# A change to a kernel

A Trainium2 kernel in raw Bass. Each change is traced through the code before it is run; then its result is given, and at the end why.

## The inputs

From the reference program:

~~~python
kernel_name = 'mk_decoder_preln_d4_seqx_r8_79ee2e'
~~~

The reference program's inputs, by name, type and shape:

~~~text
x: float32 [16, 128, 256]
ctx_1024: float32 [16, 128, 128]
fside_BxSx2_0: float32 [16, 128, 2]
mask_BxS2_bf1: bool [16, 128]
L0_attn_q_w: float32 [256, 256]
L0_attn_q_b: float32 [256]
L0_attn_k_w: float32 [256, 256]
L0_attn_k_b: float32 [256]
L0_attn_v_w: float32 [256, 256]
L0_attn_v_b: float32 [256]
L0_attn_o_w: float32 [256, 256]
L0_attn_o_b: float32 [256]
L0_xattn_Wq: float32 [256, 256]
L0_xattn_Wkv: float32 [128, 512]
L0_xattn_Wout: float32 [256, 256]
L0_xattn_bout: float32 [256]
L0_ffn_lut: float32 [16]
L0_ffn_gate_idx: int32 [688, 256]
L0_ffn_up_idx: int32 [688, 256]
L0_ffn_down_idx: int32 [256, 688]
L1_attn_Wq: float32 [256, 256]
L1_attn_bq: float32 [256]
L1_attn_Wk: float32 [256, 64]
L1_attn_bk: float32 [64]
L1_attn_Wv: float32 [256, 64]
L1_attn_bv: float32 [64]
L1_attn_Wo: float32 [64, 256]
L1_attn_bo: float32 [256]
L1_xattn_Wq: float32 [256, 2048]
L1_xattn_Wk: float32 [128, 1024]
L1_xattn_Wv: float32 [128, 1024]
L1_xattn_Wo: float32 [2048, 256]
L1_ffn_router_w: float32 [32, 256]
L1_ffn_e_bias: float32 [32]
L1_ffn_W_gate: float32 [32, 256, 128]
L1_ffn_W_up: float32 [32, 256, 128]
L1_ffn_W_down: float32 [32, 128, 256]
L1_ffn_shared_gate: float32 [256, 256]
L1_ffn_shared_up: float32 [256, 256]
L1_ffn_shared_down: float32 [256, 256]
L2_attn_Wq: float32 [256, 256]
L2_attn_bq: float32 [256]
L2_attn_Wk: float32 [64, 256]
L2_attn_bk: float32 [64]
L2_attn_Wv: float32 [64, 256]
L2_attn_bv: float32 [64]
L2_attn_Wo: float32 [256, 256]
L2_attn_bo: float32 [256]
L2_attn_q_gain: float32 [16]
L2_xattn_Wq: float32 [256, 256]
L2_xattn_bq: float32 [256]
L2_xattn_Wk: float32 [128, 256]
L2_xattn_bk: float32 [256]
L2_xattn_Wv: float32 [128, 256]
L2_xattn_bv: float32 [256]
L2_xattn_Wkv_dca: float32 [128, 512]
L2_xattn_bkv_dca: float32 [512]
L2_xattn_qn_w: float32 [16]
L2_xattn_qn_b: float32 [16]
L2_xattn_kn_w: float32 [16]
L2_xattn_kn_b: float32 [16]
L2_xattn_kn_dca_w: float32 [16]
L2_xattn_kn_dca_b: float32 [16]
L2_xattn_Wo: float32 [256, 256]
L2_xattn_bo: float32 [256]
L2_ffn_w_router: float32 [256, 8]
L2_ffn_w1: float32 [8, 256, 176]
L2_ffn_w2: float32 [8, 176, 256]
L2_ffn_w3: float32 [8, 256, 176]
L2_ffn_ws1: float32 [256, 352]
L2_ffn_ws2: float32 [352, 256]
L2_ffn_ws3: float32 [256, 352]
L3_attn_w_qkv: float32 [6144, 256]
L3_attn_w_out: float32 [256, 2048]
L3_xattn_Wq: float32 [256, 2048]
L3_xattn_Wk: float32 [128, 2048]
L3_xattn_Wv: float32 [128, 2048]
L3_xattn_Wo: float32 [2048, 256]
L3_xattn_gq: float32 [128]
L3_xattn_gk: float32 [128]
L3_ffn_router_weight: float32 [16, 256]
L3_ffn_e_bias: float32 [16]
L3_ffn_w_up: float32 [16, 256, 128]
L3_ffn_w_down: float32 [16, 128, 256]
L3_ffn_shared_up: float32 [256, 512]
L3_ffn_shared_down: float32 [512, 256]
~~~

## The kernel

This version passes the check below. Parts that the changes do not touch are left out, as marked.

~~~python
from contextlib import ExitStack
import numpy as np
import concourse.bass as bass
from concourse import mybir
ALU = mybir.AluOpType
ACT = mybir.ActivationFunctionType
AX = mybir.AxisListType
F32 = mybir.dt.float32
BF16 = mybir.dt.bfloat16
F16 = mybir.dt.float16
I32 = mybir.dt.int32
P = 128
NB = 16
D = 256
# ... lines 15 to 63 left out
        self.bank = [ctx.enter_context(nc.psum_tensor(f"bank{i}", [P, 512], F32)) for i in range(8)]
# ... lines 65 to 108 left out
def load_constants(nc, core, x_in, ident_in, blank, first, to_split=()):
    core.ident_in = nc.alloc_semaphore("ident_in")
    core.x_in = [nc.alloc_semaphore(f"x_in{g}") for g in range(NG)]
# ... lines 112 to 114 left out
    core.load_rows = load_rows
# ... lines 116 to 173 left out
def ffn_layer(nc, core, name, w_in, w_down, width, act, router=None, per=1, split_ahead=()):
# ... lines 175 to 1105 left out
    def __init__(self, nc, core, L, bank, halves=False):
        self.nc, self.core, self.bank, self.halves = nc, core, bank, halves
# ... lines 1108 to 1167 left out
def wide_attention_layer(nc, core, name, weights, kv_heads, prep, scale, ctxT=None,
# ... lines 1169 to 1174 left out
    with Layer(nc, name) as L:
        sb, sem = L.sb, L.sem
        b_q, b_k, b_v, b_s, b_p, b_o, b_y, b_t = core.bank
# ... lines 1178 to 1219 left out
        with nc.Block() as block:
# ... lines 1221 to 1243 left out
            def _(pe):
# ... lines 1245 to 1286 left out
                def heads_out(it):
# ... lines 1288 to 1291 left out
                    for j in range(HC):
                        at = P * (j * KC // HC)
                        last = nc.tensor.matmul(b_o[:, P * j:P * j + P], v[c][:, at:at + P],
                                                pT[:, P * j:P * j + P], start=True, stop=True)
                    last.then_inc(o_made, 1)
                def scores(it):
# ... lines 1298 to 1301 left out
                    if mask is not None:
                        if c == 0:
                            pe.wait_ge(mask_set, b + 1)
                        nc.tensor.matmul(b_s[:, :], one_row[:, :], mrow_b[u][:, :, :].rearrange(
                            "p h k -> p (h k)"), start=True, stop=False)
                    for j in range(HC):
                        at = P * (j * KC // HC)
                        last = nc.tensor.matmul(b_s[:, P * j:P * j + P], qT[c % 2][:, P * j:P * j + P],
# ... lines 1310 to 1405 left out
            def _(dve):
# ... lines 1407 to 1426 left out
                def keep_o(it):
                    b, u, c, f = it
                    dve.wait_ge(o_hi, f + 1)
                    nc.vector.tensor_tensor(oT[c % 2][1][:, :], b_o[:, :], oT[c % 2][0][:, :], ALU.subtract
                                            ).then_inc(oT_kept, 1)
                def less_max(it):
                    b, u, c, f = it
                    dve.wait_ge(s_made, nth(f))
                    nc.vector.tensor_reduce(smax[:, :], heads(b_s[:, :]), AX.X, ALU.max)
                    dve.drain()
                    nc.vector.tensor_tensor(heads(dif[c % 2][:, :]), heads(b_s[:, :]),
# ... lines 1438 to 1498 left out
            def _(act):
# ... lines 1500 to 1508 left out
                def keep_o(it):
                    b, u, c, f = it
                    act.wait_ge(o_made, nth(f))
                    nc.scalar.copy(oT[c % 2][0][:, :], b_o[:, :]).then_inc(o_hi, 1)
# ... lines 1513 to 1637 left out
        for _, shape in parts:
            starts.append(starts[-1] + shape[0] * shape[1])
        self.raw = [lambda c, w, at=at: arena[:, at + c:at + c + w] for at in starts[:-1]]
def context_attention_layer(nc, core, name, weights, kind, ctx, ctxT, tables=None, mask=None):
# ... lines 1642 to 1657 left out
        _, _, o_raw, v_raw = weights.raw
# ... lines 1659 to 1674 left out
    with Layer(nc, name) as L:
        sb, sem = L.sb, L.sem
        b_q, b_s, b_o, b_y, b_t, b_k = core.bank[0:6]
# ... lines 1678 to 1721 left out
        with nc.Block() as block:
# ... lines 1723 to 1742 left out
            def _(pe):
# ... lines 1744 to 1770 left out
                def scores(it):
                    b, u, c_, f = it
                    pe.wait_ge(q_lo, f + 1)
                    if merged:
# ... lines 1775 to 1778 left out
                        nc.tensor.matmul(b_s[:, :], one_row[:, :], mrow_b[u][:, :, :].rearrange("p h k -> p (h k)"),
# ... lines 1780 to 1783 left out
                    for j in range(HC):
                        for p, q in HALVES:
                            keys = cT16[u][q][:, :] if merged else kT[c_ % 2][q][:, P * j:P * j + P]
                            last = nc.tensor.matmul(b_s[:, P * j:P * j + P], qT[c_ % 2][p][:, P * j:P * j + P], keys,
# ... lines 1788 to 1818 left out
                def heads_out(it):
# ... lines 1820 to 1824 left out
                    for p, q in HALVES:
                        last = nc.tensor.matmul(b_o[:, :], c16[u][p][:, :], pT[c_ % 2][q][:, :],
# ... lines 1827 to 1885 left out
            def _(dve):
# ... lines 1887 to 1899 left out
                def keep_out(it):
                    b, u, c_, f = it
                    dve.wait_ge(o_hi, f + 1)
                    nc.vector.tensor_tensor(oT[c_ % 2][1][:, :], b_o[:, :], oT[c_ % 2][0][:, :], ALU.subtract
# ... lines 1904 to 1910 left out
                def less_max(it):
                    b, u, c_, f = it
                    dve.wait_ge(s_made, f + 1)
                    nc.vector.tensor_reduce(smax[:, :], heads(b_s[:, :]), AX.X, ALU.max)
                    dve.drain()
                    nc.vector.tensor_tensor(heads(dif[c_ % 2][:, :]), heads(b_s[:, :]),
# ... lines 1917 to 1923 left out
                def negated_max(it):
                    b, u, c_, f = it
                    dve.wait_ge(s_made, f + 1)
                    nc.vector.tensor_reduce(smax[:, :], heads(b_s[:, :]), AX.X, ALU.max)
# ... lines 1928 to 1970 left out
                def slot(b, u, c_):
                    proj, sc, ex, pr, ho, ou = (behind(b, u, c_, k, NC) for k in (K_PROJ, K_S, K_E, K_P, K_H, K_O))
                    ln = behind(b, u, c_, 0, NC)
                    summed = ou and ou[2] == 0 and not (isinstance(ou[0], int) and ou[0] == 0)
                    if merged:
# ... lines 1976 to 1981 left out
                        if summed:
# ... lines 1983 to 1987 left out
                    else:
# ... lines 1989 to 1995 left out
                        if summed:
# ... lines 1997 to 2014 left out
            def _(act):
# ... lines 2016 to 2021 left out
                def keep_out(it):
                    b, u, c_, f = it
                    act.wait_ge(o_made, f + 1)
                    nc.scalar.copy(oT[c_ % 2][0][:, :], b_o[:, :]).then_inc(o_hi, 1)
                def exponentials(it):
# ... lines 2027 to 2033 left out
                    for j in range(HC):
                        at = slice(P * j, P * j + P)
                        last = nc.scalar.activation(prob[c_ % 2][:, at], b_s[:, at], ACT.Exp,
# ... lines 2037 to 2182 left out
def small_attention_layer(nc, core, name, weights, loaded, kind, scale, tables, ctxT=None):
    HD = {"axial": 8}.get(kind, 16)
    H = {"axial": 32, "summed": 4}.get(kind, 16)
    SLOT = 4 * HD if kind == "axial" else 64
    R = 1 if kind == "summed" else 2
# ... lines 2188 to 2191 left out
    causal = kind in ("summed", "grouped")
# ... lines 2193 to 2200 left out
    F = H * HD
    NF = -(-F // P)
    FW = min(F, P)
# ... lines 2204 to 2210 left out
    LEAD = {"axial": 4, "summed": 5}.get(kind, 6)
# ... lines 2212 to 2227 left out
    with Layer(nc, name) as L:
# ... lines 2229 to 2237 left out
        b_s, b_st, b_t, b_a, b_kv, b_o = (core.bank[0:2], core.bank[2:4], core.bank[4], core.bank[5],
# ... lines 2239 to 2243 left out
        w16 = {n: [sb(f"w_{n}{i}", list(w.shape), F16) for i in range(2)] for n, w in wide_w.items()}
# ... lines 2245 to 2252 left out
        diagonal = [room([NTK, UB, P], F16) for _ in range(2)] if kind != "summed" else []
# ... lines 2254 to 2280 left out
        if kind == "summed":
            rot, pair = sb("rot", [P, D]), sb("pair", [P, 2, 4, 16])
        if kind == "grouped":
            rot, turnd = sb("rot", [P, 320]), sb("turnd", [P, 320])
        if split:
            rot, v_raw = sb("rot", [P, 512]), sb("v_raw", [P, D])
        if kind != "axial":
            raws = [sb(f"raw{u}", [P, 512 if split else 384]) for u in range(2)]
        if kind in ("grouped", "split"):
            n_rr = 20 if kind == "grouped" else 32
            ss, rr = sb("ss", [P, n_rr]), sb("rr", [P, n_rr])
        if split:
            mean = sb("mean", [P, 32])
        (tables_in, tables_ready, centred, w_hi, w_ready, zeroed) = (sem(n) for n in (
            "tables_in", "tables_ready", "centred", "w_hi", "w_ready", "zeroed"))
        (var_ready, rstd_ready, xn_ready, xn16_ready, xn_turned, xnT_kept, biased) = (sem(n) for n in (
            "var_ready", "rstd_ready", "xn_ready", "xn16_ready", "xn_turned", "xnT_kept", "biased"))
        (q_made, kv_made, q_read, k_read, v_kept, ss_ready, rr_ready, q_ready, k_ready, zq_ready, zk_ready) = (
            sem(n) for n in ("q_made", "kv_made", "q_read", "k_read", "v_kept", "ss_ready", "rr_ready",
                             "q_ready", "k_ready", "zq_ready", "zk_ready"))
        (q_turned, k_turned, qT_kept, kT_kept, s_made, found, m_ready, q2_turned, q2_kept, st_made, e_ready) = (
            sem(n) for n in ("q_turned", "k_turned", "qT_kept", "kT_kept", "s_made", "found", "m_ready",
                             "q2_turned", "q2_kept", "st_made", "e_ready"))
        (o_made, o_read, o_ready, o16_ready, o_turned, oT_kept, y_made, y_added) = (sem(n) for n in (
            "o_made", "o_read", "o_ready", "o16_ready", "o_turned", "oT_kept", "y_made", "y_added"))
        xn_hi, q_hi, k_hi, o_hi = (sem(n) for n in ("xn_hi", "q_hi", "k_hi", "o_hi"))
        c_in, c_split, cleared, q2_also = sem("c_in"), sem("c_split"), sem("cleared"), sem("q2_also")
        k_spread = [sem(f"k_spread{u}") for u in range(2)]
        with nc.Block() as block:
            @block.sync
            def _(sp):
                for n, (_, _, source) in tables.items():
                    ap = consts[n][tuple(slice(None) for _ in consts[n].shape)]
                    if len(consts[n].shape) == 3:
                        ap = ap.rearrange("p a b -> p (a b)")
                    for rows, src in source:
                        sp.dma_start(ap[rows, :], src).then_inc(tables_in, 16)
                if ctxT is not None:
                    sp.dma_start(cT[:, :, :], ctxT.rearrange("b p t -> p b t")).then_inc(c_in, 16)
                if kind != "summed":
                    sp.wait_ge(cleared, 1)
                    for b in range(NB):
                        sp.wait_ge(kT_kept, b + 1)
                        after(sp, s_made, UB * R * (b - 1))
                        for r in range(UB):
                            rows = slice(SLOT * r, SLOT * r + KS)
                            sp.dma_start(diagonal[b % 2][rows, :, r, :], kT[b % NK][rows, :, :]
                                         ).then_inc(k_spread[b % 2], 16)
            @block.tensor
            def _(pe):
                def turn_norm(b):
                    pe.wait_ge(xn16_ready, b + 1)
                    after(pe, y_added, b - AHEAD)
                    if ctxT is not None:
                        after(pe, q_read, b)
                    else:
                        after(pe, xnT_kept, b)
                    for i in range(2):
                        for k in range(KD):
                            at = P * (KD * i + k)
                            last = nc.tensor.transpose(a16[:, at:at + P], xn16[b % 2][:, i, P * k:P * k + P],
                                                       core.ident16[:, :])
                    last.then_inc(xn_turned, 1)
                def project(b):
                    if b == 0:
                        pe.wait_ge(w_ready, 1)
                    pe.wait_ge(xnT_kept, b + 1)
                    if ctxT is None:
                        after(pe, q_read, b)
                    for n, (i, j) in enumerate(HALVES):
                        for k in range(KD):
                            last = nc.tensor.matmul(b_q[:, 0:QW], xnT16[:, i, k, :], w16["q"][j][:, k, :],
                                                    start=(n + k == 0), stop=(n == 2 and k == KD - 1))
                    last.then_inc(q_made, 1)
                def project_ctx(b):
                    pe.wait_ge(c_split, b + 1)
                    after(pe, k_read, b)
                    if kind == "axial":
                        after(pe, v_kept, b)
                    for n, (i, j) in enumerate(HALVES):
                        for k in range(parts):
# ... lines 2362 to 2367 stand in the diff
                    after(pe, q2_kept, min(R * b - 2, GB))
                    if kind == "axial":
                        after(pe, q2_also, min(R * b - 2, GB))
                    z = zk[b % NZ][:, :, :].rearrange("p (t a) w -> p t (a w)", t=NTK)
                    for t in range(NTK):
                        last = nc.tensor.transpose(turned16[0:TW, P * t:P * t + P], z[:, t, :], core.ident16[:, :])
                    last.then_inc(k_turned, 1)
                def turn_q(b):
                    pe.wait_ge(zq_ready, b + 1)
                    pe.wait_ge(kT_kept, min(b + (1 if R == 2 else 2), NB))
                    after(pe, q2_kept, min(R * b - 1, GB))
                    if kind == "axial":
                        after(pe, q2_also, min(R * b - 1, GB))
                    z = zq[b % NZ][:, :, :].rearrange("p (t a) w -> p t (a w)", t=NT)
                    for t in range(NT):
                        last = nc.tensor.transpose(turned16[0:TW, P * t:P * t + P], z[:, t, :], core.ident16[:, :])
                    last.then_inc(q_turned, 1)
                def scores(g, u):
                    f, b, set_ = UB * g + u, g // R, g % R
                    if u == 0 and set_ == 0:
                        pe.wait_ge(qT_kept, b + 1)
                        if kind == "summed":
                            pe.wait_ge(kT_kept, b + 1)
                        else:
                            pe.wait_ge(k_spread[b % 2], 16 * UB * (b // 2 + 1))
                    after(pe, found, f - 1)
                    bank = b_s[f % 2]
                    if causal:
                        nc.tensor.matmul(bank[:, :], ident_b[:, :], mask_b[:, :, :].rearrange("p h k -> p (h k)"),
                                         start=True, stop=False)
                    for i in range(TU):
                        t, n = 4 * set_ + TU * u + i, UB * P
                        if kind == "summed":
                            left, right = qT[b % 2][0:KS, t, :], kT[b % NK][0:KS, t, :]
                        else:
                            left = qT[b % 2][:, t, :]
                            right = diagonal[b % 2][:, set_ if kind == "grouped" else t, :, :].rearrange(
                                "p r k -> p (r k)")
                        last = nc.tensor.matmul(bank[:, n * i:n * i + n], left, right, start=not causal,
                                                stop=not causal or i == TU - 1)
                    last.then_inc(s_made, 1)
                def turn_again(g):
                    b = g // R
                    pe.wait_ge(m_ready, g + 1)
                    after(pe, q2_kept, g)
                    after(pe, q2_also if kind == "axial" else q2_kept, g)
                    after(pe, qT_kept, min(NB, (g + 1) // R + 1))
                    after(pe, kT_kept, min(NB, (g + 2) // R + 1))
                    z = zq[b % NZ][:, :, :].rearrange("p (t a) w -> p t (a w)", t=NT)
                    for j in range(4):
                        last = nc.tensor.transpose(turned16[0:TW, P * j:P * j + P], z[:, 4 * (g % R) + j, :],
                                                   core.ident16[:, :])
                    last.then_inc(q2_turned, 1)
                def scores_by_key(g, u):
                    f, b = UB * g + u, g // R
                    if u == 0:
                        pe.wait_ge(q2_kept, g + 1)
                    after(pe, e_ready, f - 1)
                    bank = b_st[f % 2]
                    if kind == "axial" and u == 0:
                        pe.wait_ge(q2_also, g + 1)
                    if causal:
                        nc.tensor.matmul(bank[:, :], ident_b[:, :], maskT_b[:, :, :].rearrange("p h k -> p (h k)"),
                                         start=True, stop=False)
                    if kind == "grouped":
                        rows = slice(SLOT * u, SLOT * u + KX)
                        last = nc.tensor.matmul(bank[:, :], kT[b % NK][rows, g % R, :],
                                                q2T[g % 2][rows, :, :].rearrange("p j q -> p (j q)"),
                                                start=False, stop=True)
                    else:
                        for i in range(TU):
                            t, n = 4 * (g % R) + TU * u + i, UB * P
                            if kind == "summed":
                                left, right = kT[b % NK][0:KX, t, :], q2T[g % 2][0:KX, t, :]
                            else:
                                left = kT[b % NK][:, t, :]
                                right = q2X[g % 2][:, TU * u + i, :, :].rearrange("p r q -> p (r q)")
                            last = nc.tensor.matmul(bank[:, n * i:n * i + n], left, right, start=not causal,
                                                    stop=not causal or i == TU - 1)
                    last.then_inc(st_made, 1)
                def heads_out(g, u):
                    f, b = UB * g + u, g // R
                    if u == 0:
                        if g % R == 0:
                            pe.wait_ge(v_kept, b + 1)
                        if split:
                            after(pe, o_read, g)
                        elif g % R == 0:
                            after(pe, o_read, b)
                    pe.wait_ge(e_ready, f + 1)
                    for j in range(4):
                        h = head(g, u, j)
                        at = W * (h % (H // rounds))
                        hv = W * (h // 4 if kind == "grouped" else h)
                        last = nc.tensor.matmul(b_o[:, at:at + P], pT[f % 3][:, j, :], v_all[b % NV][:, hv:hv + P],
                                                start=True, stop=True)
                    last.then_inc(o_made, 1)
                def turn_out(b):
                    pe.wait_ge(o16_ready, b + 1)
                    after(pe, y_added, b)
                    pe.wait_ge(q_read if ctxT is not None else xnT_kept, min(b + AHEAD + 1, NB))
                    for i in range(2):
                        for k in range(NF):
                            at = P * (NF * i + k)
                            last = nc.tensor.transpose(a16[0:FW, at:at + P], o16[:, i, FW * k:FW * k + FW],
                                                       core.ident16[:, :])
                    last.then_inc(o_turned, 1)
                def project_out(b):
                    pe.wait_ge(oT_kept, b + 1)
                    for n, (i, j) in enumerate(HALVES):
                        for k in range(NF):
                            last = nc.tensor.matmul(b_a[:, 0:D], oT16[0:FW, i, k, :], w16["o"][j][0:FW, k, :],
                                                    start=(n + k == 0), stop=(n == 2 and k == NF - 1))
                    last.then_inc(y_made, 1)
                pe.wait_ge(tables_ready, 1)
                for s in STEPS:
                    new, back = block_of(s), block_of(s - 1)
                    pj, kt, tn, fin = project_of(s), split_of(s), turn_of(s), finish_of(s)
# ... lines 2486 to 2502 stand in the diff
                        if back is not None:
                            heads_out(back, u)
                        if new is not None and u + 2 < UB:
                            scores(new, u + 2)
                        if back is not None and u + 2 < UB:
                            scores_by_key(back, u + 2)
                    if new is not None:
                        turn_again(new)
                    if pj is not None:
                        project(pj)
                    if fin is not None:
                        project_out(fin)
            @block.vector
            def _(dve):
                for t in diagonal + (q2X if spread else []):
                    nc.vector.memset(t, 0.0)
                dve.drain().then_inc(cleared, 1)
                dve.wait_ge(tables_in, 16 * sum(len(t[2]) for t in tables.values()))
                if causal:
                    nc.vector.tensor_copy(ident_b[:, :], core.ident[:, :])
                    for to, n in ((mask_b, "causal"), (maskT_b, "causalT")):
                        nc.vector.tensor_copy(to[:, :, :], consts[n][:, :].unsqueeze(1).to_broadcast([P, 4, P]))
                if kind == "axial":
                    for i, angle in enumerate((sin_t, cos_t)):
                        a4 = angle[:, :, :].rearrange("p b (q h e) -> p b q h e", q=2, h=2)
                        for q in range(2):
                            for h in range(2):
                                for e in range(2):
                                    nc.vector.tensor_scalar(a4[:, :, q, h, e], consts["pos"][:, :, q],
                                                            FREQ[h], i * PI / 2, ALU.mult, ALU.add)
                        dve.drain()
                        nc.vector.tensor_scalar(turns[:, :, :], angle[:, :, :], 1 / (2 * PI), None, ALU.mult)
                        dve.drain()
                        nc.vector.tensor_copy(whole[:, :, :], turns[:, :, :])
                        dve.drain()
                        nc.vector.tensor_copy(turns[:, :, :], whole[:, :, :])
                        dve.drain()
                        nc.vector.scalar_tensor_tensor(angle[:, :, :], turns[:, :, :], -2 * PI, angle[:, :, :],
                                                       ALU.mult, ALU.add)
                        for op, bound, step in ((ALU.is_gt, PI, -2 * PI), (ALU.is_lt, -PI, 2 * PI)):
                            dve.drain()
                            nc.vector.tensor_scalar(turns[:, :, :], angle[:, :, :], bound, step, op, ALU.mult)
                            dve.drain()
                            nc.vector.tensor_tensor(angle[:, :, :], angle[:, :, :], turns[:, :, :], ALU.add)
                        dve.drain()
                        nc.vector.tensor_scalar(angle[:, :, :], angle[:, :, :], PI, -PI, ALU.min, ALU.max
                                                ).then_inc(angles_ready, 1)
                dve.wait_ge(loaded[0], loaded[1])
                if split:
                    by_head = lambda w: w.rearrange("p k (h d) -> p (k h) d", d=HD)
                    keys = weights["kv"].rearrange("p k (h a d) -> p (k h) a d", a=2, d=HD)[:, :, 0, :]
                    bias_k = consts["bias"][:, D:].rearrange("p (h a d) -> p h a d", a=2, d=HD)[:, :, 0, :]
                    bias_q = consts["bias"][:, 0:D].rearrange("p (h d) -> p h d", d=HD)
                    for n, w in ((32, by_head(weights["q"])), (32, keys), (16, bias_q), (16, bias_k)):
                        nc.vector.tensor_reduce(mean[:, 0:n], w, AX.X, ALU.add)
                        dve.drain()
                        nc.vector.tensor_scalar(mean[:, 0:n], mean[:, 0:n], 1.0 / HD, None, ALU.mult)
                        dve.drain()
                        nc.vector.tensor_tensor(w, w, mean[:, 0:n].unsqueeze(2).to_broadcast([P, n, HD]),
                                                ALU.subtract)
                        dve.drain()
                dve.drain().then_inc(centred, 1)
                for n, (key, w) in enumerate(wide_w.items()):
                    rows = w.shape[0]
                    dve.wait_ge(w_hi, n + 1)
                    nc.vector.scalar_tensor_tensor(w16[key][1][0:rows], w, W_SCALE, w16[key][0][0:rows],
                                                   ALU.mult, ALU.subtract)
                dve.drain().then_inc(w_ready, 1)
                if kind == "axial":
                    dve.wait_ge(angles_ready, 4)
                    nc.vector.tensor_scalar(sin_t[:, :, 0::2], sin_t[:, :, 0::2], -1.0 / W_SCALE, None, ALU.mult)
                    nc.vector.tensor_scalar(sin_t[:, :, 1::2], sin_t[:, :, 1::2], 1.0 / W_SCALE, None, ALU.mult)
                    nc.vector.tensor_scalar(cos_t[:, :, :], cos_t[:, :, :], 1.0 / W_SCALE, None, ALU.mult)
                dve.drain().then_inc(tables_ready, 1)
                def moments(b):
                    nc.vector.bn_stats(stats[:, :], core.x[:, b, :])
                    dve.drain()
                    nc.vector.bn_aggr(mv[:, :], stats[:, :])
                    dve.drain()
                    nc.vector.tensor_scalar(var[:, :], mv[:, 1:2], LN_EPS, None, ALU.add).then_inc(var_ready, 1)
# ... lines 2583 to 2607 left out
                def summed(b, stage):
# ... lines 2609 to 2720 left out
                prepare = {"axial": axial, "summed": summed, "grouped": grouped, "split": layered}[kind]
                def find_max(g, u):
                    f = UB * g + u
                    dve.wait_ge(s_made, f + 1)
                    s = b_s[f % 2][:, :].rearrange("p (h k) -> p h k", h=4)
# ... lines 2726 to 2734 left out
                def keep_out(g):
# ... lines 2736 to 2739 left out
                    o = b_o[:, 0:n * W].rearrange("p (h w) -> p h w", h=n)
# ... lines 2741 to 2769 left out
                for s in STEPS:
                    new, done = block_of(s), block_of(s - 2)
# ... lines 2772 to 2782 left out
                    for u in range(UB):
                        if new is not None:
                            find_max(new, u)
# ... lines 2786 to 2795 left out
                    if new is not None:
                        keep_max(new)
                    if new is not None and kind == "axial":
                        keep_also(new)
# ... lines 2800 to 2804 left out
            def _(act):
# ... lines 2806 to 2810 left out
                for key, w in wide_w.items():
                    nc.scalar.activation(w16[key][0][0:w.shape[0]], w, ACT.Copy, scale=W_SCALE).then_inc(w_hi, 1)
# ... lines 2813 to 2822 left out
                def keep_kT(b):
                    act.wait_ge(k_turned, b + 1)
                    after(act, st_made, UB * R * (b - NK + 1))
                    if kind != "summed" and b >= 2:
# ... lines 2827 to 2865 left out
                def keep_oT(b):
                    act.wait_ge(o_turned, b + 1)
                    after(act, y_made, b)
                    nc.scalar.copy(oT16[0:FW, :, :, :].rearrange("p i k t -> p (i k t)"), a16[0:FW, 0:2 * NF * P]
# ... lines 2870 to 2891 left out
                for s in STEPS:
                    new, back = block_of(s), block_of(s - 1)
# ... lines 2894 to 2920 left out
                    if new is not None:
                        keep_q2T(new)
# ... lines 2923 to 3009 left out
        self.nc, self.core = nc, core
# ... lines 3011 to 3081 left out
def linear_attention_layer(nc, core, name, weights, loaded, tables, look_up, fetch, later):
# ... lines 3083 to 3086 left out
    with Layer(nc, name) as L:
        sb, sem = L.sb, L.sem
        b_qk, b_v, b_x, b_t, b_kv, b_o, b_y, b_lut = core.bank
# ... lines 3090 to 3114 left out
        with nc.Block() as block:
# ... lines 3116 to 3132 left out
            def _(pe):
# ... lines 3134 to 3166 left out
                def outputs(b):
# ... lines 3168 to 3170 left out
                    for k in range(KD):
                        last = nc.tensor.matmul(b_o[:, KVW * k:KVW * k + KVW], qT[b % 2][:, k, :], kv[b % 2][:, k, :],
                                                start=True, stop=True)
                    last.then_inc(o_made, 1)
                def turn_out(b):
                    pe.wait_ge(o_kept, b + 1)
                    for k in range(KD):
                        last = nc.tensor.transpose(b_o[:, P * k:P * k + P], o_tok[b % 2][:, P * k:P * k + P],
# ... lines 3179 to 3187 left out
                for s in STEPS:
                    new, pj, kvs, out, fin = (at(s, lag) for lag in range(5))
# ... lines 3190 to 3201 left out
                    if new is not None:
                        turn(new)
# ... lines 3204 to 3208 left out
            def _(dve):
# ... lines 3210 to 3235 left out
                def keep_out(b):
                    dve.wait_ge(o_made, b + 1)
                    o = b_o[:, 0:KD * KVW].rearrange("p (k e) -> p k e", k=KD)
# ... lines 3239 to 3265 left out
                for s in STEPS:
                    new, pj, kvs, out, fin = (at(s, lag) for lag in (0, 1, 2, 3, 5))
                    if new is not None:
                        normalise(new)
# ... lines 3270 to 3286 left out
            def _(act):
# ... lines 3288 to 3304 left out
                def keep_out_turned(b):
                    act.wait_ge(o_turned, b + 1)
                    after(act, y_made, b - 1)
                    nc.scalar.copy(oT[b % 2][:, :, :].rearrange("p k t -> p (k t)"), b_o[:, 0:D]).then_inc(oT_kept, 1)
                decode.make_second_halves(act)
                for s in STEPS:
                    new, pj, kvs, out, fin = (at(s, lag) for lag in range(5))
# ... lines 3312 to 3319 left out
                    if new is not None:
                        keep_turned(new)
# ... lines 3322 to 3609 left out
def program(nc, a, out, layers):
    with ExitStack() as ctx:
        core = Core(nc, ctx, a)
# ... lines 3613 to 3630 left out
        small = {
# ... lines 3632 to 3634 left out
            "l1a": (dict(zip(("q", "o"), l1a_w)), l1a_in, "summed", 0.25, {
# ... lines 3636 to 3715 left out
~~~

## The check

Each version is built for the chip and then run in the instruction-level simulator with its race detector on. The run must end, and the outputs must be finite and agree with the reference within bounds. A version can fail by a data race, a semaphore race, a deadlock, NaN or inf, wrong values, a read of memory that it has not written, or a refusal by the build. The simulator fills memory that was never written with NaN and refuses most reads of bytes that still belong to an earlier tile.

## Change 1, to the kernel above

~~~diff
--- before.py
+++ after.py
@@ -2362,6 +2362,11 @@
                             last = nc.tensor.matmul(b_kv[:, :], c16[b % 2][:, k, i, :], w16["kv"][j][:, k, :],
                                                     start=(n + k == 0), stop=(n == 2 and k == parts - 1))
                     last.then_inc(kv_made, 1)
+                def keep_busy(n):
+                    if kind == "summed":
+                        for _ in range(n):
+                            nc.tensor.matmul(b_o[:, D:2 * D], w16["o"][0][0:FW, 0, 0:P], w16["o"][0][0:FW, 0, :],
+                                             start=True, stop=True)
                 def turn_k(b):
                     pe.wait_ge(zk_ready, b + 1)
                     after(pe, qT_kept, b if R == 2 else b - 1)
@@ -2486,17 +2491,20 @@
                     for u in range(min(2, UB)):
                         if new is not None:
                             scores(new, u)
+                    keep_busy(2)
                     for u in range(min(2, UB)):
                         if back is not None:
                             scores_by_key(back, u)
                     if kt is not None:
                         turn_k(kt)
+                    keep_busy(6)
                     if tn is not None:
                         turn_q(tn)
                     if pj is not None:
                         if ctxT is not None:
                             project_ctx(pj)
                         turn_norm(pj)
+                    keep_busy(6)
                     for u in range(UB):
                         if fin is not None and u == UB // 2:
                             turn_out(fin)
~~~

### Trace

1. The diff, hunk by hunk.
- Hunk 1 adds `keep_busy(n)` on the tensor queue. It acts only for kind "summed". It issues n matmuls into `b_o[:, D:2 * D]`, stationary `w16["o"][0][0:FW, 0, 0:P]`, moving `w16["o"][0][0:FW, 0, :]`, `start=True, stop=True`, with no wait and no increment.
- Hunk 2 calls `keep_busy(2)` after the first `scores`, `keep_busy(6)` after `turn_k`, and `keep_busy(6)` after `turn_norm`, in every step of `STEPS`.

2. Shapes for "summed". HD = 16, H = 4, so F = 64, NF = 1, FW = min(64, 128) = 64. D = 256. The output `b_o[:, 256:512]` is [128, 256] fp32, columns 256 to 511 of one 2 KiB bank of 512 fp32. The stationary operand is [64, 128], giving 128 output partitions. The moving operand is [64, 256] if the o weight has 256 columns; `project_out` multiplies `w16["o"][j][0:FW, k, :]` into `b_a[:, 0:D]`, so it has D = 256. Both are F16 in SBUF and start at partition 0. The operands are legal.

3. Is `w16["o"][0]` written before the first read? Scalar writes it with `then_inc(w_hi, 1)`; Vector waits `dve.wait_ge(w_hi, n + 1)` for each key, then `dve.drain().then_inc(w_ready, 1)`, and later `dve.drain().then_inc(tables_ready, 1)`. Tensor runs `pe.wait_ge(tables_ready, 1)` before the loop. Every w_hi increment is therefore behind the first `keep_busy`. The weights are not rewritten in the printed lines, so the reads are ordered.

4. Which bank is `b_o`? The unpacking is `b_s, b_st, b_t, b_a, b_kv, b_o = (core.bank[0:2], core.bank[2:4], core.bank[4], core.bank[5], ...`, with its tail left out. Banks 6 and 7 are what remain for `b_kv` and `b_o`. `b_q` is defined out of sight.

5. Who else touches `b_o`? `heads_out` writes `b_o[:, at:at + P]` with `at = W * (h % (H // rounds))`. For four heads, the last head starts at 3W and spans 128 columns. W is not printed; with HD = 16 plus a sum column it is likely small, and 3W + 128 remains below 256 for W up to 42. Vector's `keep_out` reads `b_o[:, 0:n * W]`, n heads. So columns are likely disjoint from 256 to 511: the data survive.

6. Does disjointness of columns suffice? The Trainium skill's page on PSUM says a tensor write and a Vector read of one bank and quadrant at once is a collision, at disjoint columns too, and guarding must be by bank. The new matmul covers all 128 partitions, hence all four quadrants, in the bank that `keep_out` reads.

7. Order of `keep_out` against `keep_busy`. The existing guard is in `heads_out`: `elif g % R == 0: after(pe, o_read, b)`, R = 1, reached at u == 0 of the next block. `keep_out` is Vector's, for `done = block_of(s - 2)`, while `heads_out(back)` works on block s - 1. Take s = 2: `heads_out` at step 1 handles block 0 and at its last u increments o_made. Tensor then goes through `turn_again`, `project`, `project_out`, and step 2's start: `scores`, then `keep_busy(2)`.

8. Vector at step 2 performs `keep_out(0)`, block s - 2, waiting on o_made and reading `b_o`. The wait `after(pe, o_read, 1)` comes only in `heads_out(1, 0)`, after all three `keep_busy` calls. So the question is whether any earlier tensor wait implies o_read >= 1.

9. `scores(2, 0)` waits `qT_kept`, `kT_kept` and `after(pe, found, f - 1)`: found relates to earlier find_max calls, of block 1, done in Vector's step 1, before `keep_out(0)` in step 2. `scores_by_key(1, u)` waits `q2_kept`, depending on m_ready of block 1, from `keep_max` in Vector step 1. `turn_k` waits `zk_ready`, `turn_q` `zq_ready`, `turn_norm` `xn16_ready`. These may be produced in Vector's step 2 among left-out lines, before or after `keep_out`; but the first `keep_busy(2)` precedes them. At that point every wait concerns Vector work of step 1 or earlier.

10. Could Vector read during the second or third group? Its step 2 has `find_max(2, u)` fed by `scores(2, u)`, just before the first group. Vector's exact place for `keep_out` is left out, but either it starts once o_made permits, near the first group, or it falls later, near groups two or three. No printed semaphore stands between the first `keep_busy` and that read in either direction.

11. The `has_written` bits: `start=True` clears them over the bank, yet `heads_out` matmuls are each `start=True, stop=True` and accumulate nothing. Values are not damaged. Nor do the additions wait on anything, so no deadlock arises.

12. Weighing: values, operands, initialisation and liveness close. The unordered tensor write against Vector's `keep_out` read in one bank does not close, and the race detector with bank conflicts is expected to report it. The remaining chance of passing rests on the detector judging by bytes alone.

Verdict before the run: it fails with a data race (chance of passing: 21 in 100).

### Result

The version failed with a data race.

~~~text
PsumBankConflict: PSUM bank conflict (core 0): DVE READ(bank7) and the earlier PE WRITE(bank7) both use PSUM bank 7, partitions 0-31, and nothing orders them: the earlier instruction is PE instruction #3194 and engine DVE is only synchronized with PE instructions through #3177.
Prior Instruction I-8659 :  PE Matmult out=[dt.float32@bank7_set+256:[[512, 128], [1, 256]]] in=[dt.float16@l1a_w_o0_set:[[256, 64], [1, 256]], dt.float16@l1a_w_o0_set:[[256, 64], [1, 128]]] start_tensor_calc=True stop_tensor_calc=True tile_size=(64, 128) tile_position=(0, 0) 
Current Instruction I-10020 : DVE Reciprocal wait:S[l1a_o_made]>=1 out=[dt.float32@l1a_orec_set:[[4, 128], [1, 4]]] in=[dt.float32@bank7_set+16:[[512, 128], [17, 4]]] 
~~~

## Trying a fix

Steps 7 and 8 found it. I-8659 (PE #3194) is a `keep_busy` matmul at `bank7_set+256`; I-10020 is the reciprocal in Vector's `keep_out`, ordered only through #3177 by `l1a_o_made` >= 1. The fillers need a bank whose reads PE has already waited for.

~~~diff
--- before.py
+++ after.py
@@ -2366,5 +2366,6 @@
                     if kind == "summed":
                         for _ in range(n):
-                            nc.tensor.matmul(b_o[:, D:2 * D], w16["o"][0][0:FW, 0, 0:P], w16["o"][0][0:FW, 0, :],
+                            spare = b_st[0 if back is None else (back + 1) % 2]
+                            nc.tensor.matmul(spare[:, D:2 * D], w16["o"][0][0:FW, 0, 0:P], w16["o"][0][0:FW, 0, :],
                                              start=True, stop=True)
                 def turn_k(b):
~~~

For "summed" `UB` is 1. The previous step's `heads_out` waited for `e_ready` past its own block, so the `b_st` bank that `scores_by_key(back, 0)` does not use is free throughout the step. Its next user starts with `start=True` over the whole bank, and `st_made` comes after the fillers. No wait is added, so no deadlock should arise. The risk is a left-out alias or another reader of `b_st`, which looks unlikely. Chance of passing: 88 in 100.

The patched version passed the check.

The run confirms that the move to `b_st` leaves no conflict the check reports; the patched version was not run on a chip. It cures the fault and keeps all three calls, their counts and their lack of waits, giving up only `b_o` as target. That the reciprocal sits in `keep_out`, and that Scalar's exponentials are the last readers of `b_st` before `e_ready`, rests on left-out lines. Waiting on `o_read` before the fillers might be another mend; it is untried, and left-out lines decide whether it could deadlock.

## Why change 1 failed

The message and the Trainium skill's PSUM page give the deciding rule: two engines on one bank and quadrant must be ordered, disjoint columns included. Before the change, `after(pe, o_read, b)` in `heads_out` stood ahead of each block's writes to `b_o`. On a chip, overlap raises `PSUM_COLLISION` and mostly corrupts the read, so the harm is real; not run.

The trace in hindsight. The verdict before the run was right. Steps 6 to 8 decided it: whole-bank rule, missing wait, guard reached only after the calls. Step 9 is false where it says "found relates to earlier find_max calls, of block 1": for `scores(2, 0)` f is 2, the threshold f - 1 is 1, and that is `find_max` of block 0, in Vector's step 0. The conclusion stands. Step 7 lists `project_out` after the `heads_out` of step 1, but no block can be finished there, since `turn_out(fin)` in step 1 stands ahead of `heads_out(0, 0)`, the first output of any block. Step 4 left the bank open; the message gives bank 7. Step 5 guessed W; the stride in the message is 17, so the last head spans columns 51 to 178. Step 10 could not place `keep_out`, whose call is left out. Step 12 doubted whether the detector goes by bytes; it goes by bank and partitions. The patched version showed no second fault.

To carry over. When filler matmuls are added to a PSUM bank that another engine reads, check that each one is ordered, before or after, against every access that engine makes to the same bank and quadrants, even where the columns are disjoint.
